# A change to a kernel

A Trainium2 kernel in Tile. Each change is traced through the code before it is run; then its result is given, and at the end why.

## The inputs

From the reference program:

~~~python
kernel_name = 'mk_conv_preact_d2_conv_nchw256_f8a961'
def setup_inputs(seed: int = 0):
    np.random.seed(seed)
    _w = jnp.asarray
    def _rec_inputs():
        import jax
        import jax.numpy as jnp
        _gk = jax.random.key(seed)
        x = -0.0002928 + 1 * jax.random.normal(jax.random.fold_in(_gk, 1), (4, 256, 64, 64), jnp.float32)
        return x
    x = _rec_inputs()
    def _L0_conv_setup():
        import jax, jax.numpy as jnp
        import numpy as np
        from jax import lax
        NUM_HEADS = 8
        HEAD_DIM = 32
        DIM = NUM_HEADS * HEAD_DIM
        SR = 2
        B, H, W = (4, 64, 64)
        key = jax.random.key(seed)
        ks = jax.random.split(key, 6)
        x = jax.random.normal(ks[0], (B, DIM, H, W), dtype=jnp.float32)
        Wq = jax.random.normal(ks[1], (DIM, DIM), dtype=jnp.float32) * (1.0 / np.sqrt(DIM))
        Wk = jax.random.normal(ks[2], (DIM, DIM, SR, SR), dtype=jnp.float32) * (1.0 / np.sqrt(DIM * SR * SR))
        Wv = jax.random.normal(ks[3], (DIM, DIM, SR, SR), dtype=jnp.float32) * (1.0 / np.sqrt(DIM * SR * SR))
        rel_h = jax.random.normal(ks[4], (1, NUM_HEADS, HEAD_DIM, 1, H // SR), dtype=jnp.float32)
        rel_w = jax.random.normal(ks[5], (1, NUM_HEADS, HEAD_DIM, W // SR, 1), dtype=jnp.float32)
        return {'x': x, 'Wq': Wq, 'Wk': Wk, 'Wv': Wv, 'rel_h': rel_h, 'rel_w': rel_w}
    _L0_conv_all = _L0_conv_setup()
    _L0_conv_in = {k: v for k, v in _L0_conv_all.items() if k in ('Wq', 'Wk', 'Wv', 'rel_h', 'rel_w', )}
    del _L0_conv_all
    def _L1_conv_setup():
        import jax, jax.numpy as jnp
        import numpy as np
        from jax import lax
        DIM = 256
        NUM_HEADS = 8
        AREA = 4
        HEAD_DIM = DIM // NUM_HEADS
        def _conv1x1(x, w, b):
            return jnp.einsum('bchw,oc->bohw', x, w) + b[None, :, None, None]
        def _dwconv7(x, w, b):
            y = lax.conv_general_dilated(x, w, window_strides=(1, 1), padding=[(3, 3), (3, 3)], dimension_numbers=('NCHW', 'OIHW', 'NCHW'), feature_group_count=x.shape[1])
            return y + b[None, :, None, None]
        key = jax.random.key(seed)
        ks = jax.random.split(key, 7)
        B, C, H, W = (4, DIM, 64, 64)
        x = jax.random.normal(ks[0], (B, C, H, W), dtype=jnp.float32)
        s = 0.02
        w_qkv = jax.random.normal(ks[1], (3 * C, C), dtype=jnp.float32) * s
        b_qkv = jnp.zeros((3 * C,), dtype=jnp.float32)
        w_pe = jax.random.normal(ks[2], (C, 1, 7, 7), dtype=jnp.float32) * s
        b_pe = jnp.zeros((C,), dtype=jnp.float32)
        w_proj = jax.random.normal(ks[3], (C, C), dtype=jnp.float32) * s
        b_proj = jnp.zeros((C,), dtype=jnp.float32)
        return {'x': x, 'w_qkv': w_qkv, 'b_qkv': b_qkv, 'w_pe': w_pe, 'b_pe': b_pe, 'w_proj': w_proj, 'b_proj': b_proj}
    _L1_conv_all = _L1_conv_setup()
    _L1_conv_in = {k: v for k, v in _L1_conv_all.items() if k in ('w_qkv', 'b_qkv', 'w_pe', 'b_pe', 'w_proj', 'b_proj', )}
    del _L1_conv_all
    return {
        "x": x,
        "L0_conv_Wq": _L0_conv_in["Wq"],
        "L0_conv_Wk": _L0_conv_in["Wk"],
        "L0_conv_Wv": _L0_conv_in["Wv"],
        "L0_conv_rel_h": _L0_conv_in["rel_h"],
        "L0_conv_rel_w": _L0_conv_in["rel_w"],
        "L1_conv_w_qkv": _L1_conv_in["w_qkv"],
        "L1_conv_b_qkv": _L1_conv_in["b_qkv"],
        "L1_conv_w_pe": _L1_conv_in["w_pe"],
        "L1_conv_b_pe": _L1_conv_in["b_pe"],
        "L1_conv_w_proj": _L1_conv_in["w_proj"],
        "L1_conv_b_proj": _L1_conv_in["b_proj"],
    }
~~~

## The kernel

This version passes the check below. Parts that the changes do not touch are left out, as marked.

~~~python
from collections import deque
from contextlib import ExitStack
import concourse.bass as bass
import concourse.tile as tile
from concourse import mybir
from concourse.masks import make_identity
from concourse._compat import with_exitstack
FP = mybir.dt.float32
I32 = mybir.dt.int32
AF = mybir.ActivationFunctionType
ALU = mybir.AluOpType
AX = mybir.AxisListType
P = 128
B, C, HH, WW = 4, 256, 64, 64
N = HH * WW
CT = C // P
NH, HD = 8, 32
NAREA = 4
TA = N // NAREA
RA = HH // NAREA
MK = 1024
NKT = MK // P
CH = 512
NCH = N // CH
RC = CH // WW
HALO = 3
RH = HH // 2
PW = WW + 2 * HALO
RP = RA + 2 * HALO
XP = WW + 8
BAND = HH // 2 + 2 * HALO
BROWS = 42
TC = 8
NTAP = 49
EPS = 1e-5
SCALE = HD ** -0.5
MAX_STEPS = [[0, 1], [2, 3], [4], [5], [6], [7], [], []]
LIMIT = 1e25
BLOCKS = [("A", b) for b in range(B)] + [("B", b) for b in range(B)]
UNITS = 2 * NCH
# ... lines 41 to 58 left out
):
    nc = tc.nc
    V, S, G, T = nc.vector, nc.scalar, nc.gpsimd, nc.tensor
    const = ctx.enter_context(tc.tile_pool(name="const", bufs=1))
    pool = ctx.enter_context(tc.tile_pool(name="work", bufs=1))
    psum = ctx.enter_context(tc.tile_pool(name="psum", bufs=1, space=bass.MemoryType.PSUM))
    dram = ctx.enter_context(tc.tile_pool(name="dram", bufs=1, space=bass.MemoryType.DRAM))
    xv = x.rearrange("b (t p) n -> b p t n", p=P)
    ov = out.rearrange("b (t p) n -> b p t n", p=P)
    xmid = [[dram.tile([P, CT, CH], FP, name=f"xmid_{b}_{c}") for c in range(NCH)] for b in range(B)]
    attd = [[dram.tile([P, CT, CH], FP, name=f"attd_{b}_{c}") for c in range(NCH)] for b in range(B - 1)]
    vals = dram.tile([HH + 2 * HALO + BROWS - BAND, C, B, XP], FP, name="vals")
    conv = dram.tile([C, B, N], FP, name="conv")
    bands = dram.tile([C // TC, 9, BROWS + HH // 2 - 1, TC], FP, name="bands")
    def chunk_tile(name):
        return pool.tile([P, CT, CH], FP, tag="chunk", name=name, bufs=6)
    def load_chunk(b, c, name):
        xc = chunk_tile(f"{name}_{b}_{c}")
        nc.sync.dma_start(xc, xv[b][:, :, c * CH : (c + 1) * CH])
        return xc
    first = [pool.tile([P, CT, CH], FP, tag="p", name=f"first_{c}", bufs=10) for c in range(NCH)]
    for c in range(NCH):
        nc.sync.dma_start(first[c], xv[0][:, :, c * CH : (c + 1) * CH])
    wq0_sb = const.tile([P, CT, C], FP, name="wq0_sb")
    wk0_sb = const.tile([P, CT, 4, C], FP, name="wk0_sb")
    wv0_sb = const.tile([P, CT, 4, C], FP, name="wv0_sb")
    wqkv_sb = const.tile([P, CT, 3, C], FP, name="wqkv_sb")
    wp_sb = const.tile([P, CT, C], FP, name="wp_sb")
# ... lines 87 to 89 left out
    relh_sb = const.tile([P, CT, 32], FP, name="relh_sb")
    relw_sb = const.tile([P, CT, 32], FP, name="relw_sb")
# ... lines 92 to 95 left out
    bqkv_sb = const.tile([P, 3, CT], FP, name="bqkv_sb")
    nc.sync.dma_start(bqkv_sb, bqkv.rearrange("k (t p) -> p k t", p=P))
    bpe_sb = const.tile([P, CT], FP, name="bpe_sb")
    nc.sync.dma_start(bpe_sb, bpe.rearrange("(t p) -> p t", p=P))
    bproj_sb = const.tile([P, CT], FP, name="bproj_sb")
    nc.sync.dma_start(bproj_sb, bproj.rearrange("(t p) -> p t", p=P))
    bpv_sb = const.tile([P, CT], FP, name="bpv_sb")
    V.tensor_add(bpv_sb, bpe_sb, bqkv_sb[:, 2, :])
    gmat = const.tile([P, P // 8, 8], FP, name="gmat")
# ... lines 105 to 114 left out
    neghalf = const.tile([P, CT], FP, name="neghalf")
    G.memset(neghalf, -0.5)
    ones = const.tile([P, HD], FP, name="ones")
    G.memset(ones, 1.0)
    eps = const.tile([P, 1], FP, name="eps")
    G.memset(eps, EPS)
    vouts = [const.tile([P, CT, RC, XP], FP, name=f"vout_{n}") for n in range(2)]
    for vout in vouts:
        G.memset(vout, 0.0)
    sums = const.tile([P, 2, len(BLOCKS) * UNITS], FP, name="sums")
    def product(out, lhsT, rhs, start, stop):
        for i in range(4):
            cols = slice(HD * i, HD * i + HD)
            T.matmul(out[cols, :], lhsT=lhsT[:, cols], rhs=rhs, start=start, stop=stop)
    def ps_pair(name):
        return psum.tile([P, 2, CH], FP, tag="s", name=name, bufs=3)
    def ps_side(name):
        return psum.tile([P, CH], FP, tag="side", name=name, bufs=1)
    plan = {}
    def at(g, j, f):
        g, j = g + int(j // NKT), int(j % NKT)
        plan.setdefault((g, j), []).append(f)
    side = deque()
    def task(parts, f, *args):
        side.append([parts, f(*args)])
    def advance():
        side[0][0] -= 1
        try:
            next(side[0][1])
        except StopIteration:
            assert side[0][0] == 0
            side.popleft()
    def need(made, key):
        while key not in made:
            advance()
        return made[key]
    stats, norms = {}, {}
    def stats_of(key):
        if key not in stats:
            stats[key] = pool.tile([P, CT, NCH, 6], FP, tag="st", name=f"st_{key[0]}{key[1]}", bufs=2)
        return stats[key]
    def plan_norm(key, g, j):
        name = f"{key[0]}{key[1]}"
        made = {}
        def aggregate():
            for tag, cols in (("mv", 2), ("gmean", 1), ("dev", 1), ("gvar", 1)):
                shape = [P, CT, cols] if cols > 1 else [P, CT]
                made[tag] = pool.tile(shape, FP, tag=tag, name=f"{tag}_{name}", bufs=2)
            mv = made["mv"]
            for t in range(CT):
                V.bn_aggr(out=mv[:, t, :], in_=stats[key][:, t].rearrange("p c s -> p (c s)"))
        def means():
            mv, mean, dev = made["mv"], made["gmean"], made["dev"]
            ps = ps_pair(f"gm_{name}")[:, 0, :CT]
            T.matmul(ps, lhsT=gmat, rhs=mv[:, :, 0], start=True, stop=True)
            S.copy(mean, ps)
            V.tensor_sub(dev, mv[:, :, 0], mean)
            V.tensor_mul(dev, dev, dev)
            V.tensor_add(dev, dev, mv[:, :, 1])
        def variances():
            ps = ps_pair(f"gv_{name}")[:, 0, :CT]
            T.matmul(ps, lhsT=gmat, rhs=made["dev"], start=True, stop=True)
            S.activation(made["gvar"], ps, AF.Identity, bias=eps)
            norm = pool.tile([P, 2, CT], FP, tag="norm", name=f"norm_{name}", bufs=8)
            shift, rstd = norm[:, 0, :], norm[:, 1, :]
            G.tensor_tensor(rstd, made["gvar"], neghalf, ALU.pow)
            G.tensor_tensor(shift, made["gmean"], rstd, ALU.mult)
            G.tensor_scalar(shift, shift, -1.0, None, ALU.mult)
            norms[key] = shift, rstd
        at(g, j, aggregate)
        at(g, j + 1, means)
        at(g, j + 3, variances)
    def normalize(key, dst, src, t):
        shift, rstd = norms[key]
        S.activation(dst, src, AF.Identity, bias=shift[:, t : t + 1], scale=rstd[:, t : t + 1])
    qs, ks, vs, atts, dens, avs = {}, {}, {}, {}, {}, {}
    def k_tile(key):
        return pool.tile([P, 2, MK], FP, tag="k", name="k_" + "_".join(map(str, key)), bufs=2)
    def v_tile(key):
        return pool.tile([P, NKT, C], FP, tag="v", name="v_" + "_".join(map(str, key)), bufs=2)
    def scores(unit, j):
        q, k = unit[1](), unit[2]()
        p = [pool.tile([P, 2, CH], FP, tag="p", name="p", bufs=10) for _ in range(2)]
        pairs = [ps_pair("s"), ps_pair("s")]
        for h in range(4):
            rows = slice(HD * h, HD * h + HD)
            T.matmul(
                pairs[h // 2][:, h % 2, :], lhsT=k[rows, unit[0], j * P : (j + 1) * P], rhs=q[rows, :],
                start=True, stop=True,
            )
        for i in range(2):
            S.activation(p[i], pairs[i], AF.Exp, scale=SCALE)
        return p
    def weighted(unit, j, p, av):
        v = unit[3]()
        for h in range(4):
            T.matmul(
                av[HD * h : HD * h + HD, :], lhsT=v[:, j, unit[0] * P + HD * h : unit[0] * P + HD * h + HD],
                rhs=p[h // 2][:, h % 2, :], start=(j == 0), stop=(j == NKT - 1),
            )
    def divisors(g, p):
        dens[g] = ps_pair("den")[:, 0, :]
        for h in range(4):
            T.matmul(
                dens[g][HD * h : HD * h + HD, :], lhsT=ones, rhs=p[h // 2][:, h % 2, :], start=True, stop=True,
            )
    def divide(g, unit):
        den_sb = pool.tile([P, CH], FP, tag="den", name="den_sb", bufs=1)
        few = pool.tile([P, 2, CH // HD], FP, tag="few", name="few", bufs=2)
        rows = dram.tile([4, CH], FP, tag="rows", name=f"rows_{g}", bufs=4)
        S.copy(den_sb, dens.pop(g))
        if g == len(units) - 1:
            rb = pool.tile([P, CH], FP, tag="p", name="rb", bufs=10)
            V.reciprocal(rb, den_sb)
            V.tensor_mul(unit[4]()[:, unit[0], :], avs.pop(g), rb)
            V.tensor_reduce(sums[:, 0, g : g + 1], den_sb, AX.X, ALU.add)
            V.tensor_reduce(sums[:, 1, g : g + 1], rb, AX.X, ALU.add)
            return
        nc.sync.dma_start(rows, den_sb[0:P:HD, :])
        nc.sync.dma_start(few[:, 0, :], rows.rearrange("h (q n) -> (h q) n", n=CH // HD))
        made = {}
        def reciprocals():
            rb = made["rb"] = pool.tile([P, CH], FP, tag="rb", name="rb", bufs=1)
            recs = dram.tile([4, CH], FP, tag="recs", name=f"recs_{g}", bufs=4)
            V.reciprocal(few[:, 1, :], few[:, 0, :])
            V.tensor_reduce(sums[:, :, g], few, AX.X, ALU.add)
            nc.sync.dma_start(recs.rearrange("h (q n) -> (h q) n", n=CH // HD), few[:, 1, :])
            for h in range(4):
                nc.sync.dma_start(rb[HD * h : HD * h + HD, :], recs[h : h + 1, :].to_broadcast([HD, CH]))
        def multiply():
            V.tensor_mul(unit[4]()[:, unit[0], :], avs.pop(g), made["rb"])
        at(g + 1, 5, reciprocals)
        at(g + 2, 1, multiply)
    def att_of(key):
        if key not in atts:
            atts[key] = pool.tile([P, CT, CH], FP, tag="att", name="att_" + "_".join(map(str, key)), bufs=1)
        return atts[key]
    def plan_a(b, u, prep):
        key = ("A", b)
        early = prep - (5 if b > 1 else 0)
        areas = {}
        seen = {}
        def look(c):
            seen[c] = first[c] if b == 0 else load_chunk(b, c, "xs")
        def add_stats(c):
            for t in range(CT):
                V.bn_stats(out=stats_of(key)[:, t, c, :], in_=seen[c][:, t, :])
        taps = {}
        def load(a):
            areas[a] = [first[2 * a + half] if b == 0 else load_chunk(b, 2 * a + half, "xa") for half in range(2)]
        def make_taps(a):
            h = pool.tile([P, CT, TA], FP, tag="h", name=f"taps_{b}_{a}", bufs=3)
            taps[a] = h.rearrange("p t (u w n) -> p t u w n", u=2, w=2)
            for half, part in enumerate(areas.pop(a)):
                pixels = part.rearrange("p t (i u j w) -> p t u w i j", u=2, w=2, j=32)
                for t in range(CT):
                    for i in range(2):
                        normalize(
                            key,
                            taps[a][:, t, i, :, P * half : P * half + P].rearrange("p w (i j) -> p w i j", j=32),
                            pixels[:, t, i], t,
                        )
        def make_k(a, qd):
            if "k" not in taps:
                taps["k"] = k_tile(key)
            k, ps = taps["k"], ps_side(f"k0ps_{b}_{a}_{qd}")[:, :256]
            for n in range(8):
                t, i, w = n // 4, n // 2 % 2, n % 2
                product(
                    ps, lhsT=wk0_sb[:, t, 2 * i + w, qd * P : (qd + 1) * P], rhs=taps[a][:, t, i, w],
                    start=(n == 0), stop=(n == 7),
                )
                if n % 2 and n < 7:
                    yield
            S.copy(k[:, qd, a * 256 : (a + 1) * 256], ps)
            if a == NAREA - 1:
                rows = k[:, qd, :].rearrange("p (i j) -> p i j", j=32)
                V.tensor_add(rows, rows, relh_sb[:, qd : qd + 1, :].to_broadcast([P, 32, 32]))
                V.tensor_add(rows, rows, relw_sb[:, qd, :].unsqueeze(2).to_broadcast([P, 32, 32]))
                if qd == 1:
                    ks[key] = k
        def make_v(a, m):
            if "v" not in taps:
                taps["v"] = v_tile(key)
            v, ps = taps["v"], ps_side(f"v0ps_{b}_{a}_{m}")[:, :C]
            for n in range(8):
                t, i, w = n // 4, n // 2 % 2, n % 2
                product(
                    ps, lhsT=taps[a][:, t, i, w, m * P : (m + 1) * P], rhs=wv0_sb[:, t, 2 * i + w, :],
                    start=(n == 0), stop=(n == 7),
                )
                if n % 2 and n < 7:
                    yield
            S.copy(v[:, 2 * a + m, :], ps)
            if a == NAREA - 1 and m == 1:
                vs[key] = v
        for c in range(NCH):
            at(early + c // 2, 4 * (c % 2), lambda c=c: look(c))
            at(early + c // 2, 4 * (c % 2) + 3, lambda c=c: add_stats(c))
        plan_norm(key, early + 4, 1)
        for a in range(NAREA):
            g = early + 5.5 + (prep + 14 - early - 5.5) / NAREA * a
            at(0, int(NKT * (g - 0.8)), lambda a=a: load(a))
            at(0, int(NKT * (g - 0.3)), lambda a=a: make_taps(a))
            for n in range(2):
                at(0, int(NKT * (g + 0.6 * n)), lambda a=a, n=n: task(4, make_k, a, n))
                at(0, int(NKT * (g + 0.6 * n + 1.2)), lambda a=a, n=n: task(4, make_v, a, n))
        xcs, hqs, made_q = {}, {}, {}
        def fetch(c):
            hqs[c] = load_chunk(b, c, "hq")
        def norm_chunk(c):
            for t in range(CT):
                normalize(key, hqs[c][:, t, :], hqs[c][:, t, :], t)
        def make_q(c, qd):
            if qd == 0:
                made_q[c] = pool.tile([P, 2, CH], FP, tag="q", name=f"q0_{b}_{c}", bufs=2)
            hq, ps = hqs[c], ps_side(f"q0ps_{b}_{c}_{qd}")
            for t in range(CT):
                product(
                    ps, lhsT=wq0_sb[:, t, qd * P : (qd + 1) * P], rhs=hq[:, t, :], start=(t == 0), stop=(t == CT - 1)
                )
                if t == 0:
                    yield
            S.copy(made_q[c][:, qd, :], ps)
            if qd == 1:
                qs["A", b, c] = made_q.pop(c)
                hqs.pop(c)
        def load_residual(c):
            xcs[c] = load_chunk(b, c, "xc")
        def add_residual(c):
            V.tensor_add(xcs[c], xcs[c], atts["A", b, c])
        def store_chunk(c):
            xc = xcs.pop(c)
            for t in range(CT):
                V.bn_stats(out=stats_of(("B", b))[:, t, c, :], in_=xc[:, t, :])
            nc.sync.dma_start(xmid[b][c], xc)
        for c in range(NCH):
            g = u + 2 * c
            at(g - 3, 4, lambda c=c: fetch(c))
# ... lines 354 to 365 left out
                lambda n=n: att_of(("A", b, n // 2)),
            )
            for n in range(UNITS)
        ]
    def plan_b(b, u):
        key = ("B", b)
        hs = {}
        def load(a):
            hs[a] = pool.tile([P, CT, TA], FP, tag="h", name=f"h1_{b}_{a}", bufs=3)
            for half in range(2):
                nc.sync.dma_start(hs[a][:, :, half * CH : (half + 1) * CH], xmid[b][2 * a + half])
        def norm(a):
            for t in range(CT):
                normalize(key, hs[a][:, t, :], hs[a][:, t, :], t)
        kvs = {}
        def make_k(a, qd, half):
            if qd == 0 and half == 0:
                kvs["k"] = k_tile(("B", b, a))
            k, ps = kvs["k"], ps_side(f"k1ps_{b}_{a}_{qd}_{half}")
            for t in range(CT):
                product(
                    ps, lhsT=wqkv_sb[:, t, 1, qd * P : (qd + 1) * P],
                    rhs=hs[a][:, t, half * CH : (half + 1) * CH], start=(t == 0), stop=(t == CT - 1),
                )
                if t == 0:
                    yield
            S.activation(
                k[:, qd, half * CH : (half + 1) * CH], ps, AF.Identity, bias=bqkv_sb[:, 1, qd : qd + 1]
            )
            if qd == 1 and half == 1:
                ks["B", b, a] = k
        def make_v(a, n):
            if n == 0:
                kvs["v"] = v_tile(("B", b, a))
            v, ps = kvs["v"], ps_side(f"v1ps_{b}_{a}_{n}").rearrange("p (m c) -> p m c", m=2)
            for m in range(2):
                kt = 2 * n + m
                for t in range(CT):
                    product(
                        ps[:, m, :], lhsT=hs[a][:, t, kt * P : (kt + 1) * P],
                        rhs=wqkv_sb[:, t, 2, :], start=(t == 0), stop=(t == CT - 1),
                    )
                if m == 0:
                    yield
            S.copy(v[:, 2 * n : 2 * n + 2, :], ps)
            if n == 3:
                vs["B", b, a] = v
        def make_q(c, qd):
            if qd == 0:
                kvs["q"] = pool.tile([P, 2, CH], FP, tag="q", name=f"q1_{b}_{c}", bufs=2)
            q, ps = kvs["q"], ps_side(f"q1ps_{b}_{c}_{qd}")
            for t in range(CT):
                product(
                    ps, lhsT=wqkv_sb[:, t, 0, qd * P : (qd + 1) * P],
                    rhs=hs[c // 2][:, t, (c % 2) * CH : (c % 2 + 1) * CH],
                    start=(t == 0), stop=(t == CT - 1),
                )
                if t == 0:
                    yield
            S.activation(q[:, qd, :], ps, AF.Identity, bias=bqkv_sb[:, 0, qd : qd + 1])
            if qd == 1:
                qs["B", b, c] = q
        for a in range(NAREA):
            g = u + 4 * a
            at(g - 6, 3, lambda a=a: load(a))
            at(g - 5, 2, lambda a=a: norm(a))
            for n in range(4):
                at(g - 4, 1 + 4 * n, lambda a=a, n=n: task(2, make_k, a, n // 2, n % 2))
                at(g - 2, 1 + 3 * n, lambda a=a, n=n: task(2, make_v, a, n))
        for c in range(NCH):
            for qd in range(2):
                at(u + 2 * c - 2, 4, lambda c=c, qd=qd: task(2, make_q, c, qd))
        rest, made_x = {}, {}
        def store_att(c):
            nc.sync.dma_start(attd[b][c], atts.pop(("B", b, c)))
        def load_rest(c):
            cv = chunk_tile(f"cv_{b}_{c}")
            nc.sync.dma_start(cv, conv[:, b, c * CH : (c + 1) * CH].rearrange("(t p) n -> p t n", p=P))
            att = None
            if b < B - 1:
                att = chunk_tile(f"at_{b}_{c}")
                nc.sync.dma_start(att, attd[b][c])
            rest[c] = cv, att
        def add_conv(c):
            cv, att = rest[c]
            if att is None:
                att = atts["B", b, c]
            for t in range(CT):
                V.scalar_tensor_tensor(cv[:, t, :], cv[:, t, :], bpv_sb[:, t : t + 1], att[:, t, :], ALU.add, ALU.add)
        def project(c, to):
            cv, ps = rest[c][0], ps_side(f"ops_{b}_{c}_{to}")
            if to == 0:
                made_x[c] = chunk_tile(f"xm_{b}_{c}")
                nc.sync.dma_start(made_x[c], xmid[b][c])
            for t in range(CT):
                product(
                    ps, lhsT=wp_sb[:, t, to * P : (to + 1) * P], rhs=cv[:, t, :], start=(t == 0), stop=(t == CT - 1)
                )
                if t == 0:
                    yield
            xm = made_x[c]
            V.scalar_tensor_tensor(xm[:, to, :], ps, bproj_sb[:, to : to + 1], xm[:, to, :], ALU.add, ALU.add)
            if to == 1:
                rest.pop(c)
                nc.sync.dma_start(ov[b][:, :, c * CH : (c + 1) * CH], made_x.pop(c))
        for c in range(NCH):
            g, j = u + 2 * c + 3, 2
            if b < B - 1:
                at(g, j + 1, lambda c=c: store_att(c))
                g, j = 0, int(NKT * (late + spread * (b * NCH + c)))
            else:
                at(g, j, lambda c=c: add_conv(c))
                for to in range(CT):
                    at(g, j, lambda c=c, to=to: task(2, project, c, to))
                g, j = g - 1, 4
            at(g, j, lambda c=c: load_rest(c))
            if b < B - 1:
                at(g, j + 4, lambda c=c: add_conv(c))
                for to in range(CT):
                    at(g, j + 5, lambda c=c, to=to: task(2, project, c, to))
        return [
            (
                n % 2,
                lambda n=n: need(qs, ("B", b, n // 2))[:, n % 2, :],
                lambda n=n: need(ks, ("B", b, n // 4)),
                lambda n=n: need(vs, ("B", b, n // 4)),
                lambda n=n: att_of(("B", b, n // 2)),
            )
            for n in range(UNITS)
        ]
    def plan_zeros(g):
        def zeros():
            zero = pool.tile([P, 8 * B * XP], FP, tag="rows", name="zero", bufs=2)
            V.memset(zero, 0.0)
            for lo, hi in ((0, 3), (67, 71), (71, 74)):
                nc.sync.dma_start(
                    vals[lo:hi].rearrange("r c b x -> (r c b x)").rearrange("(p n) -> p n", n=8 * B * XP),
                    zero[: (hi - lo) * C // 8],
                )
            flat = bands.rearrange("k x i c -> (k x i c)").rearrange("(p n) -> p n", p=P)
            nc.sync.dma_start(flat, zero[:, : flat.shape[1]])
        def taps():
            tap = pool.tile([NTAP, C], FP, tag="cout", name="tap", bufs=2)
            nc.sync.dma_start(tap, wpe.rearrange("c k -> k c"))
            for n in range(7):
                nc.sync.dma_start(
                    bands[:, :7, BAND - 1 - n, :].rearrange("k x c -> x k c"),
                    tap[7 * n : 7 * n + 7, :].rearrange("x (k c) -> x k c", c=TC),
                )
        at(g, 0, zeros)
        at(g, 2, taps)
    stored = {}
    def plan_values(b, c, start):
        made = {}
        def load():
            made["h"] = chunk_tile(f"hv_{b}_{c}")
            nc.sync.dma_start(made["h"], xmid[b][c])
        def norm():
            for t in range(CT):
                normalize(("B", b), made["h"][:, t, :], made["h"][:, t, :], t)
        def values(t):
            h, vout = made["h"], vouts[c % 2]
            ps = ps_side(f"vals_ps_{b}_{c}_{t}")
            for tt in range(CT):
                product(
                    ps, lhsT=wqkv_sb[:, tt, 2, t * P : (t + 1) * P], rhs=h[:, tt, :],
                    start=(tt == 0), stop=(tt == CT - 1),
                )
                if tt == 0:
                    yield
            S.activation(
                vout[:, t, :, HALO : HALO + WW], ps.rearrange("p (r w) -> p r w", w=WW), AF.Identity,
                bias=bqkv_sb[:, 2, t : t + 1],
            )
            if t == CT - 1:
                stored[b, c] = True
                for r in range(RC):
                    nc.sync.dma_start(
                        vals[HALO + HH - 1 - c * RC - r, :, b, :].rearrange("(t p) x -> p t x", p=P), vout[:, :, r, :]
                    )
        when = int(start * NKT)
        at(0, when, load)
        at(0, when + 5, norm)
        for t in range(CT):
            at(0, when + 7, lambda t=t: task(2, values, t))
    band_tiles = {}
    def plan_conv(n, start):
        made = {}
        def load():
            row, size = C * B * XP, 4 * B * XP
            need(stored, (B - 1, NCH - 1))
            made["x"] = xs = pool.tile([3 * BROWS, 2, 4, B, XP], FP, tag="rows", name=f"rows_{n}", bufs=2)
            for half in range(2):
                for s in range(3):
                    nc.sync.dma_start(
                        xs[s * BROWS : (s + 1) * BROWS, half].rearrange("p c b x -> p (c b x)")[:, : size - s],
                        bass.AP(
                            tensor=vals.tensor, offset=vals.offset + (1 - half) * (HH // 2) * row + n * size + s,
                            ap=[[row, BROWS], [1, size - s]],
                        ),
                    )
            k, part = divmod(4 * n, TC)
            if part == 0:
                band = band_tiles[k] = pool.tile([3 * BROWS, 3, HH // 2, TC], FP, tag="band", name=f"band_{k}", bufs=2)
                step = (BROWS + HH // 2 - 1) * TC
                for s in range(3):
                    nc.sync.dma_start(
                        band[s * BROWS : (s + 1) * BROWS].rearrange("p g y c -> p g (y c)"),
                        bass.AP(
                            tensor=bands.tensor, offset=bands.offset + (9 * k + s) * step,
                            ap=[[TC, BROWS], [3 * step, 3], [1, HH // 2 * TC]],
                        ),
                    )
        def convolve():
            xs, (k, part) = made.pop("x"), divmod(4 * n, TC)
            ps = ps_side(f"conv_ps_{n}").rearrange("p (i b x) -> p i b x", i=2, b=B)
            for i in range(2):
                for g in range(3):
                    for m in range(4):
                        c = 2 * (m // 2) + i
                        T.matmul(
                            ps[HD * m : HD * m + HD, i], lhsT=band_tiles[k][:, g, :, part + c],
                            rhs=xs[:, m % 2, c, :, 3 * g : 3 * g + WW], start=(g == 0), stop=(g == 2),
                        )
                    if (i, g) in ((0, 1), (1, 0)):
                        yield
            out = pool.tile([P, 2 * B, WW], FP, tag="cout", name=f"cout_{n}", bufs=2)
            S.copy(out, ps.rearrange("p i b x -> p (i b) x"))
            for ch in range(2):
                nc.sync.dma_start(
                    conv[4 * n + 2 * ch : 4 * n + 2 * ch + 2].rearrange("i b (y x) -> y (i b) x", x=WW),
                    out[HH * ch : HH * (ch + 1)],
                )
        when = int(start * NKT)
        at(0, when, load)
        at(0, when + 4, lambda: task(3, convolve))
    begin, pace = 70.5, 0.6
    late, spread = begin + pace * (C // 4) + 1.5, 0.6
    units = []
    ends = {}
    for i, (layer, b) in enumerate(BLOCKS):
        u = i * UNITS
        if layer == "A":
            units += plan_a(b, u, u - UNITS)
            ends[b] = u + UNITS
            plan_norm(("B", b), u + UNITS + 1, 7)
        else:
            units += plan_b(b, u)
    plan_zeros(2)
    for b in range(B):
        for c in range(NCH):
            plan_values(b, c, ends[b] + 1.8 + (0.4 if b == B - 1 else 2.3 if b < B - 2 else 1.8) * c)
    for n in range(C // 4):
        plan_conv(n, begin + pace * n)
    later, now = {}, [0]
    def soon(steps, f):
        later.setdefault(now[0] + steps, []).append(f)
    def do(g, j):
        for f in plan.pop((g, j), []):
            f()
    for g, j in sorted(k for k in plan if k[0] < 0):
        do(g, j)
        while side:
            advance()
    engines = mybir.EngineType
    ctx.enter_context(
        tc.manual_schedule(engines={engines.PE, engines.Activation, engines.DVE, engines.Pool, engines.SP})
    )
    def sum_up(g, j, ps):
        for i in range(2):
            if j:
                soon(1, lambda i=i: V.tensor_add(ps[0][i], ps[0][i], ps[j][i]))
        if j == NKT - 1:
            soon(2, lambda: divisors(g, ps[0]))
            soon(2, lambda: divide(g, units[g]))
    before = None
    last = len(units) * NKT
    while now[0] < last or plan or later or side:
        g, j = divmod(now[0], NKT)
        if now[0] < last:
            if j == 0:
                ps = {}
            ps[j] = scores(units[g], j)
        do(g, j)
        if before is not None:
            weighted(*before)
            if j == 0:
                avs[g - 1] = pool.tile([P, CH], FP, tag="av", name="av_sb", bufs=2)
                S.copy(avs[g - 1], before[3])
        waiting = sum(n for n, _ in side)
        for _ in range(min(waiting, 1 + (waiting > 8) + (waiting > 20) - (j == 1))):
            advance()
        before = None
        if now[0] < last:
            if j == 0:
                av = psum.tile([P, CH], FP, tag="av", name="av", bufs=1)
            sum_up(g, j, ps)
            before = units[g], j, ps[j], av
        for f in later.pop(now[0], []):
            f()
        now[0] += 1
    within = pool.tile([P, 2 * len(units)], FP, tag="p", name="within", bufs=10)
    V.tensor_scalar(within, sums.rearrange("p k g -> p (k g)"), LIMIT, None, ALU.is_le)
    least = pool.tile([P, 1], FP, tag="least", name="least", bufs=1)
    V.tensor_reduce(least, within, AX.X, ALU.min)
    ps = ps_pair("count")[0:1, 0, 0:1]
    T.matmul(ps, lhsT=least, rhs=ones[:, 0:1], start=True, stop=True)
    V.tensor_scalar(bad, ps, -1.0, float(P), ALU.mult, ALU.add)
class PairUnit:
    def __init__(self, group, qd, s):
        self.group, self.qd, self.s = group, qd, s
@with_exitstack
def general_path(
    ctx: ExitStack,
    tc: tile.TileContext,
    x: bass.AP,
    wq0: bass.AP,
    wk0: bass.AP,
    wv0: bass.AP,
    relh: bass.AP,
    relw: bass.AP,
    wqkv: bass.AP,
    bqkv: bass.AP,
    wpe: bass.AP,
    bpe: bass.AP,
    wproj: bass.AP,
    bproj: bass.AP,
    out: bass.AP,
):
    nc = tc.nc
    V, S, G, T = nc.vector, nc.scalar, nc.gpsimd, nc.tensor
    const = ctx.enter_context(tc.tile_pool(name="gconst", bufs=1))
    pool = ctx.enter_context(tc.tile_pool(name="gwork", bufs=1))
    psum = ctx.enter_context(tc.tile_pool(name="gpsum", bufs=1, space=bass.MemoryType.PSUM))
    xv = x.rearrange("b (t p) n -> b p t n", p=P)
    ov = out.rearrange("b (t p) n -> b p t n", p=P)
    def load_x(b):
        tiles = []
        for a in range(NAREA):
            xt = pool.tile([P, CT, TA], FP, tag="x", name=f"x_{a}", bufs=5)
            nc.sync.dma_start(xt, xv[bass.ds(b, 1)].rearrange("o p t n -> p (o t) n")[:, :, a * TA : (a + 1) * TA])
            tiles.append(xt)
        return tiles
    wq0_sb = const.tile([P, CT, C], FP, name="wq0_sb")
    wk0_sb = const.tile([P, CT, 4, C], FP, name="wk0_sb")
    wv0_sb = const.tile([P, CT, 4, C], FP, name="wv0_sb")
    wqkv_sb = const.tile([P, CT, 3, C], FP, name="wqkv_sb")
    wp_sb = const.tile([P, CT, C], FP, name="wp_sb")
    S.dma_start(wk0_sb, wk0.rearrange("(t p) k o -> p t k o", p=P))
    S.dma_start(wv0_sb, wv0.rearrange("(t p) k o -> p t k o", p=P))
    S.dma_start(wq0_sb, wq0.rearrange("(t p) o -> p t o", p=P))
    relh_sb = const.tile([P, CT, 32], FP, name="relh_sb")
    relw_sb = const.tile([P, CT, 32], FP, name="relw_sb")
    S.dma_start(relh_sb, relh.rearrange("(t p) j -> p t j", p=P))
    S.dma_start(relw_sb, relw.rearrange("(t p) j -> p t j", p=P))
    G.dma_start(wqkv_sb, wqkv.rearrange("(t p) k o -> p t k o", p=P))
    G.dma_start(wp_sb, wproj.rearrange("(t p) o -> p t o", p=P))
    wpe_sb = const.tile([P, CT, 49], FP, name="wpe_sb")
    G.dma_start(wpe_sb, wpe.rearrange("(t p) k -> p t k", p=P))
    bqkv_sb = const.tile([P, 3, CT], FP, name="bqkv_sb")
    G.dma_start(bqkv_sb, bqkv.rearrange("k (t p) -> p k t", p=P))
    bpe_sb = const.tile([P, CT], FP, name="bpe_sb")
    G.dma_start(bpe_sb, bpe.rearrange("(t p) -> p t", p=P))
    bproj_sb = const.tile([P, CT], FP, name="bproj_sb")
    G.dma_start(bproj_sb, bproj.rearrange("(t p) -> p t", p=P))
    bv_row = const.tile([1, C], FP, name="bv_row")
    G.dma_start(bv_row, bqkv[2:3, :])
    ident = const.tile([P, P], FP, name="ident")
    make_identity(nc, ident)
    gmat = const.tile([P, P // 8, 8], FP, name="gmat")
    G.memset(gmat, 0.125)
    G.affine_select(
        out=gmat, in_=gmat, compare_op=ALU.is_ge, fill=0.0, base=0,
        pattern=[[-8, P // 8], [0, 8]], channel_multiplier=1,
    )
    G.affine_select(
        out=gmat, in_=gmat, compare_op=ALU.is_ge, fill=0.0, base=7,
        pattern=[[8, P // 8], [0, 8]], channel_multiplier=-1,
    )
    gmat = gmat.rearrange("p g e -> p (g e)")
    neghalf = const.tile([P, CT], FP, name="neghalf")
    G.memset(neghalf, -0.5)
    ones_row = const.tile([1, P], FP, name="ones_row")
    G.memset(ones_row, 1.0)
    def ps_small(name):
        return psum.tile([P, CH], FP, tag="m", name=name, bufs=1)
    def ps_wide(name):
        return psum.tile([P, 2, CH], FP, tag="s", name=name, bufs=3)
    def ps_any(name, wide):
        return ps_wide(name)[:, 0, :] if wide else ps_small(name)
    bv_bc = const.tile([P, C], FP, name="bv_bc")
    bv_ps = ps_small("bv_ps")
    T.matmul(bv_ps[:, :C], lhsT=ones_row, rhs=bv_row, start=True, stop=True)
    V.tensor_copy(bv_bc, bv_ps[:, :C])
    def stats_tile(name):
        return pool.tile([P, CT, 2 * NAREA, 6], FP, tag="st", name=name, bufs=2)
    def add_stats(st, xt, a, half):
        for t in range(CT):
            V.bn_stats(out=st[:, t, 2 * a + half, :], in_=xt[:, t, half * CH : (half + 1) * CH])
    def group_stats(st, name):
        mv = pool.tile([P, CT, 2], FP, tag="mv", name=f"mv_{name}", bufs=2)
# ... lines 767 to 770 left out
        mean = pool.tile([P, CT], FP, tag="gmean", name=f"gmean_{name}", bufs=2)
        V.tensor_copy(mean, mean_ps[:, :CT])
        dev = pool.tile([P, CT], FP, tag="dev", name=f"dev_{name}", bufs=2)
# ... lines 774 to 778 left out
        var = pool.tile([P, CT], FP, tag="gvar", name=f"gvar_{name}", bufs=2)
        V.tensor_scalar_add(var, var_ps[:, :CT], EPS)
        rstd = pool.tile([P, CT], FP, tag="rstd", name=f"rstd_{name}", bufs=2)
        G.tensor_tensor(rstd, var, neghalf, ALU.pow)
        return mean, rstd
    def normed(xtiles, mean, rstd, r0, r1, name):
        h = pool.tile([P, CT, RP * WW], FP, tag="h", name=f"h_{name}", bufs=2)
        for a in range(NAREA):
            lo, hi = max(r0, a * RA), min(r1, (a + 1) * RA)
            if lo < hi:
                for t in range(CT):
# ... lines 790 to 796 left out
    def pair_tiles(tag, cols, bufs, name):
        return [pool.tile([P, cols], FP, tag=tag, name=f"{name}_{s}", bufs=bufs) for s in range(2)]
    def k_tiles(name):
        tiles = pair_tiles("k", MK, 6, name)
        for kt in tiles:
            G.memset(kt[32:33, :], 1.0)
            G.memset(kt[96:97, :], 1.0)
        return tiles
    def v_tile(name):
        v = pool.tile([P, NKT, NH // 2, 3, HD], FP, tag="v", name=name, bufs=2)
        for kt in range(NKT):
            G.memset(v[:, kt, :, 1, :], 1.0)
        return v
    def by_head_pairs(ap):
        return ap.rearrange("p (g e d) -> p g e d", e=2, d=HD)
    def spread_heads(tiles, cols, ps, bias):
        for i in range(4):
            dst = tiles[i % 2][64 * (i // 2) : 64 * (i // 2) + 32, cols]
            rows = slice(32 * i, 32 * i + 32)
            if bias is None:
                (S.copy if i < 2 else V.tensor_copy)(dst, ps[rows, :])
            elif i < 2:
                S.activation(dst, ps[rows, :], AF.Identity, bias=bias[rows, :])
            else:
                V.tensor_scalar_add(dst, ps[rows, :], bias[rows, :])
    def project_heads(tiles, cols, w, h, hcols, bias, name, wide=False):
        ps = ps_any(name, wide)
        for t in range(CT):
            T.matmul(ps, lhsT=w[:, t, :], rhs=h[:, t, hcols], start=(t == 0), stop=(t == CT - 1))
        spread_heads(tiles, cols, ps, bias)
    def max_item(u, n):
        qt, half = n // 2, n % 2
        if n == 0:
            u.mx = pool.tile([P, 4, 2, 2], FP, tag="mx", name="mx", bufs=2)
# ... lines 831 to 839 left out
    def max_join(u):
        u.nm = pool.tile([P, 4, 2], FP, tag="nm", name="nm", bufs=2)
        V.tensor_reduce(u.nm, u.mx, AX.X, ALU.max, negate=True)
    def max_rows(u):
        ps = ps_small("nm_rows")
        for i in range(2):
            r = 32 + 64 * i
            for qt in range(4):
                T.matmul(
                    ps[r : r + 1, qt * P : (qt + 1) * P],
                    lhsT=u.nm[:, qt, i : i + 1], rhs=ident, start=True, stop=True,
                )
            S.copy(u.q[r : r + 1, :], ps[r : r + 1, :])
    def probs(u, kt):
        s = ps_wide("s_exp")
        for i in range(2):
            rows = slice(64 * i, 64 * i + 33)
            T.matmul(
                s[:, i, :], lhsT=u.k[rows, kt * P : (kt + 1) * P], rhs=u.q[rows, :],
                start=True, stop=True,
            )
        p = pool.tile([P, 2, CH], FP, tag="p", name="p", bufs=3)
        S.activation(p, s, AF.Exp, scale=SCALE)
        return p
    def weighted(u, av, kt, p):
        for i in range(2):
            T.matmul(
                av[64 * i : 64 * i + 64, :], lhsT=u.v[:, kt, 2 * u.qd + i, u.s : u.s + 2, :],
                rhs=p[:, i, :], start=(kt == 0), stop=(kt == NKT - 1),
            )
    def divide(u, av):
        rc = pool.tile([P, CH], FP, tag="rc", name="rc", bufs=2)
        for i in range(2):
            o = slice(64 * i + 32 * u.s, 64 * i + 32 * u.s + 32)
            d = slice(64 * i + 32 - 32 * u.s, 64 * i + 64 - 32 * u.s)
            V.reciprocal(rc[o, :], av[d, :])
            row = 32 * (u.s + 2 * i)
            V.tensor_mul(u.att[row : row + 32, u.qd, :], av[o, :], rc[o, :])
    def attend(groups, side):
        units = [PairUnit(g, g % 2, s) for g in range(len(groups)) for s in range(2)]
        def open_unit(u):
            q, k, u.v_of, u.att_of = groups[u.group]()
            u.q, u.k = q[u.s], k[u.s]
        open_unit(units[0])
        for n in range(8):
            max_item(units[0], n)
        max_join(units[0])
        max_rows(units[0])
        for ui, u in enumerate(units):
            nx = units[ui + 1] if ui + 1 < len(units) else None
            u.v, u.att = u.v_of(), u.att_of()
            av = psum.tile([P, CH], FP, tag="av", name="av", bufs=1)
# ... lines 892 to 912 left out
            weighted(u, av, NKT - 1, before)
            divide(u, av)
    def att_tile(name):
        return pool.tile([P, CT, CH], FP, tag="att", name=name, bufs=3)
    def layer0(b, xs):
# ... lines 918 to 924 left out
        for a in range(NAREA):
            h = pool.tile([P, CT, RP * WW], FP, tag="h", name=f"h_0kv_{a}", bufs=2)
# ... lines 927 to 934 left out
            for qd in range(2):
# ... lines 936 to 942 left out
                kp = pool.tile([P, CH], FP, tag="rc", name="kp", bufs=2)
# ... lines 944 to 963 left out
        def make_h(a):
            hs[a] = normed(xs, mean, rstd, a * RA, (a + 1) * RA, f"0_{a}")
        def make_q(g, wide=False):
            c, qd = g // 2, g % 2
            qs[g] = pair_tiles("q", CH, 4, f"q0_{g}")
            project_heads(
                qs[g], slice(0, CH), wq0_sb[:, :, qd * P : (qd + 1) * P], hs[c // 2],
                slice((c % 2) * CH, (c % 2 + 1) * CH), None, f"q0ps_{g}", wide,
            )
        def att_of(c):
            if c not in atts:
                atts[c] = att_tile(f"att0_{c}")
            return atts[c]
        def add_residual(c):
            a, half = c // 2, c % 2
            xc = xs[a][:, :, half * CH : (half + 1) * CH]
            G.tensor_tensor(xc, xc, atts[c], ALU.add)
        def finish(c):
            add_stats(st1, xs[c // 2], c // 2, c % 2)
# ... lines 983 to 1000 left out
    def layer1(b, xs, st):
        mean, rstd = group_stats(st, f"1")
        hs, qs, ks, vs, atts, pads, accs = {}, {}, {}, {}, {}, {}, {}
        def rows_of(a):
            return max(0, a * RA - HALO), min(HH, (a + 1) * RA + HALO)
        def make_h(a):
            hs[a] = normed(xs, mean, rstd, *rows_of(a), f"1_{a}")
        def own(a, c0, n):
            off = (a * RA - rows_of(a)[0]) * WW + c0
            return slice(off, off + n)
        def make_q(g, wide=False):
            a, half, qd = g // 4, g // 2 % 2, g % 2
            qs[g] = pair_tiles("q", CH, 4, f"q1_{g}")
            project_heads(
                qs[g], slice(0, CH), wqkv_sb[:, :, 0, qd * P : (qd + 1) * P], hs[a],
                own(a, half * CH, CH), bqkv_sb[:, 0, qd : qd + 1], f"q1ps_{g}", wide,
            )
        def make_k(a, qd, half, wide=False):
            if half == 0:
                ks[a, qd] = k_tiles(f"k1_{a}_{qd}")
            project_heads(
                ks[a, qd], slice(half * CH, (half + 1) * CH), wqkv_sb[:, :, 1, qd * P : (qd + 1) * P],
                hs[a], own(a, half * CH, CH), bqkv_sb[:, 1, qd : qd + 1],
                f"k1ps_{a}_{qd}_{half}", wide,
            )
# ... lines 1026 to 1040 left out
        def make_pad(a, t):
            r0, r1 = rows_of(a)
            pad = pool.tile([P, RP, PW], FP, tag=f"pad{t}", name=f"pad_{a}_{t}", bufs=1)
            pads[a, t] = pad
            G.memset(pad, 0.0)
            for lo in range(r0, r1, 8):
                hi = min(lo + 8, r1)
                n = (hi - lo) * WW
                ps = ps_small(f"pad_ps_{a}_{t}_{lo}")
# ... lines 1050 to 1061 left out
        def tap(a, n):
            dy, dx = n // 7, n % 7
            if n == 0:
                for t in range(CT):
                    accs[a, t] = pool.tile([P, TA], FP, tag=f"acc{t}", name=f"acc_{a}_{t}", bufs=1)
# ... lines 1067 to 1074 left out
            tmp = pool.tile([P, TA], FP, tag="tmp", name="tmp", bufs=2)
            S.activation(tmp.rearrange("p (r w) -> p r w", w=WW), src[1], AF.Copy, scale=w[1])
            G.tensor_tensor(accs[a, 1], accs[a, 1], tmp, ALU.add)
        def att_of(c):
            if c not in atts:
                atts[c] = att_tile(f"att1_{c}")
            return atts[c]
# ... lines 1082 to 1140 left out
def two_attention_layers(tc: tile.TileContext, *args: bass.AP):
    nc = tc.nc
    with tc.tile_pool(name="verdict", bufs=1) as pool:
        bad = pool.tile([1, 1], I32, name="bad")
        direct_path(tc, *args, bad)
        count = nc.values_load(
            bad, min_val=0, max_val=P, skip_runtime_bounds_check_because="a count of partitions"
        )
        with tc.If(count > 0):
            general_path(tc, *args)
# ... lines 1151 to 1153 left out
):
# ... lines 1155 to 1173 left out
    args = [
        nc.dram_tensor(f"in_{k}", v.shape, mybir.dt.from_np(v.dtype), kind="ExternalInput").ap()
        for k, v in given.items()
    ]
    args.append(nc.dram_tensor("out_0", (B, C, N), FP, kind="ExternalOutput").ap())
# ... lines 1179 to 1183 left out
~~~

## The check

Each version is built for the chip and then run in the instruction-level simulator with its race detector on. The run must end, and the outputs must be finite and agree with the reference within bounds. A version can fail by a data race, a semaphore race, a deadlock, NaN or inf, wrong values, a read of memory that it has not written, or a refusal by the build. The simulator fills memory that was never written with NaN and refuses most reads of bytes that still belong to an earlier tile. Tile gives a tile its slot at its first write; tiles of one tag take their slots in the order in which the code first writes them, while other ready work may be reordered; a deadlock over slots is found when the kernel is built.

## Change 1, to the kernel above

~~~diff
--- before.py
+++ after.py
@@ -243,8 +243,8 @@
                 nc.sync.dma_start(rb[HD * h : HD * h + HD, :], recs[h : h + 1, :].to_broadcast([HD, CH]))
         def multiply():
             V.tensor_mul(unit[4]()[:, unit[0], :], avs.pop(g), made["rb"])
-        at(g + 1, 5, reciprocals)
-        at(g + 2, 1, multiply)
+        at(g + 1, 6, reciprocals)
+        at(g + 2, 2, multiply)
     def att_of(key):
         if key not in atts:
             atts[key] = pool.tile([P, CT, CH], FP, tag="att", name="att_" + "_".join(map(str, key)), bufs=1)
@@ -636,8 +636,8 @@
             if j:
                 soon(1, lambda i=i: V.tensor_add(ps[0][i], ps[0][i], ps[j][i]))
         if j == NKT - 1:
-            soon(2, lambda: divisors(g, ps[0]))
-            soon(2, lambda: divide(g, units[g]))
+            soon(3, lambda: divisors(g, ps[0]))
+            soon(3, lambda: divide(g, units[g]))
     before = None
     last = len(units) * NKT
     while now[0] < last or plan or later or side:
@@ -653,7 +653,7 @@
                 avs[g - 1] = pool.tile([P, CH], FP, tag="av", name="av_sb", bufs=2)
                 S.copy(avs[g - 1], before[3])
         waiting = sum(n for n, _ in side)
-        for _ in range(min(waiting, 1 + (waiting > 8) + (waiting > 20) - (j == 1))):
+        for _ in range(min(waiting, 1 + (waiting > 8) + (waiting > 20) - (j == 2))):
             advance()
         before = None
         if now[0] < last:
~~~

### Trace

1. Hunks in order.
   - Hunk 1: `reciprocals` moves from (g+1,5) to (g+1,6), and `multiply` from (g+2,1) to (g+2,2). Touches `few`, `rb`, `recs`, `avs`, and the `att` tile.
   - Hunk 2: `divisors` and `divide` go from `soon(2)` to `soon(3)`. Touches PSUM tag "s", the `p` tiles of j=0, `den_sb`, `rows`.
   - Hunk 3: the step in which one side advance is withheld moves from j=1 to j=2. Touches the order of tasks using PSUM tag "side".

2. Hunk 2 timing. Unit g at j=7 is step 8g+7, so `divide` now runs at 8g+10, that is (g+1,2), in the `later` part. The last add `ps[0] += ps[7]` is `soon(1)`, step 8g+8, so the sums are complete before `divisors`. In the list for 8g+10 the entry from 8g+7 comes first and `divisors` precedes `divide`, so `dens[g]` exists when popped.

3. Do ten `p` slots still suffice? At step 8g+10 the live tiles are unit g's `ps[0]` (2), unit g+1's `ps[0]` (2), `ps[1]` (2) until `weighted` and its add, and the new `ps[2]` (2). That is 8 of 10, and the old pair is last read in this step. At 8g+11 there are `ps[0]`, `ps[2]`, `ps[3]`, which is 6. Slots are not short.

4. PSUM: `den` takes one of three two-bank "s" slots and `S.copy(den_sb, dens.pop(g))` follows directly on ScalarE. The next `scores` writes two pairs after that copy in code order. 6 + 1 + 1 banks is unchanged.

5. Hunk 1 producers. `divide` at (g+1,2) registers (g+1,6) and (g+2,2), both in the future, so neither is dropped. `few` (2 bufs) and `den_sb` (1 buf) turn over once per unit. `rb` (1 buf) is filled at (g+1,6), read at (g+2,2), and refilled by the next unit at (g+2,6), after that read. `avs[g]` is written at (g+1,0) and read at (g+2,2); `avs[g+2]` comes at (g+3,0), so two buffers hold.

6. Who reads what `multiply` writes? It writes `unit[4]()[:, unit[0], :]`, one half of an `att` tile. For layer B, chunk c, the halves come from units u+2c and u+2c+1. The second is written at (u+2c+3,2) now, formerly (u+2c+3,1).
   - For b < 3: `at(g, j + 1, lambda c=c: store_att(c))` with `g, j = u + 2 * c + 3, 2` runs at j=3, still after the write.
   - For b = 3: `at(g, j, lambda c=c: add_conv(c))` runs at (u+2c+3,2), the very step of `multiply`.

7. Which comes first inside that step? `at` appends to `plan[(g, j)]`, and `do` runs the list in order. `add_conv` was appended while `plan_b` ran, before the main loop. `multiply` is appended from inside `divide`, during the loop. So `add_conv` is issued first.

8. Numbers: u = 112 for ("B",3), c = 0. Unit 112's `divide` is at (113,2) and its `multiply` at (114,2), giving half 0 and the tile's first write. Unit 113's `divide` is at (114,2), its `multiply` at (115,2). `add_conv(0)` is also at (115,2) and earlier in the list. It takes `att = atts["B", b, c]` because `attd` is not loaded for b = 3, then for t=1 reads `att[:, 1, :]`, which no instruction of this tile has written. Tag "att" has `bufs=1`, so those bytes carry the previous chunk's tile. A middle chunk c=3 gives `multiply` and `add_conv` both at (121,2), same order. For c=7 the last unit, 127, divides directly at (128,2), before `add_conv` at (129,2); that one is sound.

9. Can a dependency rescue this? Dependencies follow the traced order, so the later `multiply` becomes a write after the read, not its producer. VectorE is among the engines in `manual_schedule`, so the order also stays as written.

10. Layer A: `add_residual` reads `atts["A", b, c]`, but its `at` line lies in the omitted part of `plan_a`; nothing is concluded there.

11. Hunk 3: each unit still withholds one advance, merely a step later. Tasks run in `deque` order, `need` still advances on demand, and `min(waiting, ...)` never goes below 0. Nothing breaks here.

12. Weighing: steps 2 to 5 and 11 are sound. Step 8 is certain on every schedule: `V.scalar_tensor_tensor` reads half an `att` tile before its write. The expected first failure is a refused read of bytes belonging to an earlier tile, with wrong values only as the consequence were that read allowed.

Verdict before the run: it reads memory that it has not written, or goes out of bounds (chance of passing: 4 in 100).

### Result

The version read memory that it had not written, or went out of bounds.

~~~text
RuntimeError: Attempt to read data for sbuf tensor att_B_3_0_26793 (id: 2868) accessed memory that's potentially conflicting with
  - att_B_2_7_26336 (line 250, id: 2816)
~~~

## Trying a fix

Steps 7 and 8 found this fault. The refused read of `att_B_3_0` is `add_conv(0)` at (115,2), listed ahead of unit 113's `multiply`; `att_B_2_7` is the tile last held in the single "att" slot. The repair must put `multiply` ahead of `add_conv`.

~~~diff
--- before.py
+++ after.py
@@ -245,5 +245,5 @@
             V.tensor_mul(unit[4]()[:, unit[0], :], avs.pop(g), made["rb"])
         at(g + 1, 6, reciprocals)
-        at(g + 2, 2, multiply)
+        plan.setdefault((g + 2, 2), []).insert(0, multiply)
     def att_of(key):
         if key not in atts:
~~~

The insertion puts unit 113's `multiply` ahead of `add_conv(0)` in the list for (115,2), and likewise for every later chunk, while all moved steps stay. No side task or chunk tile changes its place, so slot counts stay those of the version that built. Its inputs come from earlier steps. The remaining risk is a later fault hidden by this stop, likely only near the last units; that looks small. Chance of passing: 91 in 100.

The patched version passed the check.

The run confirms the reordered list in the simulator; the patched version was not run on a chip. The patch cures the fault and keeps the moved steps, but `multiply` now leads each of its lists, whatever else they hold. Moving `add_conv` and `project` a step later would be another place. "likewise for every later chunk" is false for chunk 7: unit 127 has no `multiply`, and `divide` writes its half at (128,2).

## Why change 1 failed

`do` issues a step's list in order, and `at` appends. A function planned at setup therefore comes ahead of one that `divide` appends to the same step during the loop. The rule comes from these two helpers in the code.

Before the change `multiply` ran at j=1 and `add_conv` at j=2, so the step numbers kept the write first. A chip would be harmed: the issued order is wrong, so half of the sum would take the earlier chunk's values (not run).

The trace in hindsight. The trace's verdict was right, and steps 6 to 9 decided it. Recount: unit 113's `divide` is at 8·113+10 = 914 = (114,2) and its `multiply` at (115,2); c = 3 gives (121,2); unit 127 divides at (128,2), before (129,2). All agree. Step 6 states the tie for every chunk of b = 3, which is false for chunk 7; step 8 rightly excepts it.

Step 10 left `add_residual` open. Its step is still not shown. The failing run stopped only at a tile of layer B, so likely it did not share the fault. The pass of the patched version cannot settle that, because `multiply` now comes first in its step there too.

The patched version keeps every step and delay that the change moved, and its pass agrees with steps 2 to 5 and 11 in the simulator. No run tested hunk 2 or hunk 3 alone.

To carry over. When a producer registered at run time is moved to a later step of a plan, compare its new step with every reader planned at setup; on a tie, the entry appended first is issued first.
